# A decoder with causal attention, cross-attention and mixture-of-experts layers

A Trainium2 kernel in raw Bass, and a series of changes to it. Each change is traced through the code, then its result is given.

The kernel takes two batches of four 128-token tiles through a sequence of stages: causal attention, cross-attention, causal attention, experts, divergence attention, a second cross-attention and a second set of experts. SP loads the inputs in groups with one semaphore each, PE runs the matmuls and transposes into eight PSUM banks, ACT copies results out and computes the exponentials, and DVE does the reductions, normalisations and additions to `x`. Pool first writes the constant parts of `v9`, `vr`, `qs`, `ks` and `qkT`, and later scales the cross-attention probabilities. The engines are ordered by explicit semaphores alone. `zeroed` receives one increment after the memsets of the first four buffers and one after the two memsets of `qkT`, and PE, ACT and DVE each wait for 2.

## The inputs

The reference program's inputs, by name, type and shape:

~~~text
x: float32 [2, 512, 128]
ctx_1024: float32 [2, 154, 128]
mask_BxSxS2_bk1: bool [2, 512, 154]
L0_attn_w_qkv: float32 [384, 128]
L0_attn_w_proj: float32 [128, 128]
L0_attn_q_norm_w: float32 [8]
L0_attn_k_norm_w: float32 [8]
L0_xattn_Wq: float32 [128, 1024]
L0_xattn_Wk: float32 [128, 1024]
L0_xattn_Wv: float32 [128, 1024]
L0_xattn_Wo: float32 [1024, 128]
L0_xattn_bo: float32 [128]
L0_ffn_ln1_w: float32 [128]
L0_ffn_c_attn_w: float32 [128, 384]
L0_ffn_c_proj_w: float32 [128, 128]
L0_ffn_ln2_w: float32 [128]
L0_ffn_router_w: float32 [128, 8]
L0_ffn_w1: float32 [128, 2048]
L0_ffn_w2: float32 [2048, 128]
L1_xattn_Wq: float32 [128, 128]
L1_xattn_bq: float32 [128]
L1_xattn_Wk: float32 [128, 128]
L1_xattn_bk: float32 [128]
L1_xattn_Wv: float32 [128, 128]
L1_xattn_bv: float32 [128]
L1_ffn_rw1: float32 [128, 128]
L1_ffn_rb1: float32 [128]
L1_ffn_rw2: float32 [128, 8]
L1_ffn_rb2: float32 [8]
L1_ffn_we1: float32 [8, 128, 512]
L1_ffn_be1: float32 [8, 512]
L1_ffn_we2: float32 [8, 512, 128]
L1_ffn_be2: float32 [8, 128]
~~~

## The kernel

This version passes the check below. Parts that the changes do not touch are left out, as marked.

~~~python
from contextlib import ExitStack
import concourse.bass as bass
from concourse import mybir
P = 128
NB = 2
NT = 4
TOK = NT * P
CTX = 154
REM = CTX - P
RP = 32
HC = CTX // 2
H = 16
HD = 8
XD = 64
XC = H * XD // P
NP = H // 2
TERM = 6
SLOT = 64
E = 8
F0 = 256 // P
F1 = 512 // P
EPS_LN = 1e-5
EPS_RMS = 1e-6
LOWEST = -3.4028234663852886e38
SELF_SCALE = HD ** -0.5
X_SCALE = XD ** -0.5
L1X_SCALE = P ** -0.5
ALU = mybir.AluOpType
ACT = mybir.ActivationFunctionType
FP = mybir.dt.float32
BF = mybir.dt.bfloat16
U8 = mybir.dt.uint8
AX = mybir.AxisListType.X
CHUNKS = [[(0, 0)], [(1, 0), (3, 384)], [(2, 0)]]
PT_AT = [0, TOK, 2 * TOK, TOK + 384]
C_ID, C_CAUSAL, C_CAUSALT, C_COS, C_SIN, C_TRI, C_END = 0, 128, 640, 768, 800, 832, 896
def decoder(nc, a, out):
    with ExitStack() as ctx:
        def sb(name, shape, dt=FP):
            return ctx.enter_context(nc.sbuf_tensor(name, shape, dt))
        sems = {}
        def sem(name):
            if name not in sems:
                sems[name] = ctx.enter_context(nc.semaphore(name))
            return sems[name]
        bank = [ctx.enter_context(nc.psum_tensor(f"bank{i}", [P, 512], FP)) for i in range(8)]
# ... lines 47 to 53 left out
        tri = con[:, C_TRI:C_TRI + 64].rearrange("p (e j) -> p e j", e=E)
        w_qkv = [sb("w_qkv0", [P, 3 * P]), sb("w_qkv2", [P, 3 * P])]
        w_proj = [sb("w_proj0", [P, P]), sb("w_proj2", [P, P])]
        qk_w = sb("qk_w", [P, 2, HD])
# ... lines 58 to 81 left out
        z = sb("z", [P, NB * NT, P])
        zT = sb("zT", [P, NB, TOK])
        ln_stats = sb("ln_stats", [P, NT, 6])
        ln_mv = sb("ln_mv", [P, NT, 2])
# ... lines 86 to 99 left out
        slots = sb("slots", [P, 2, NT * H * SLOT], BF)
        qs, ks = (slots[:, i, :].rearrange("p (n c) -> p n c", c=SLOT) for i in range(2))
        v9 = sb("v9", [P, NT, H, 32])
        o_quad = sb("o_quad", [P, TOK])
# ... lines 104 to 144 left out
        def tiles(b):
            return slice(NT * b, NT * b + NT)
        loads = [
# ... lines 148 to 150 left out
            ("con", con[:], a["con"]),
            ("att0", w_qkv[0][:], a["w_qkvT"]),
            ("qk_w", qk_w[:, 0, :], a["qn"].to_broadcast([P, HD])),
            ("qk_w", qk_w[:, 1, :], a["kn"].to_broadcast([P, HD])),
# ... lines 155 to 164 left out
            ("wo_x", wo_x, a["xWo"].rearrange("(c p) n -> p c n", p=P)),
            ("att2", w_qkv[1][:], a["c_attn"]),
            ("att2", w_proj[1][:], a["c_proj"]),
            ("router", router[:], a["router"]),
            ("moe0", w1[0][:], a["w1"]),
            ("moe0", w2[0][:], a["w2"].rearrange("(c p) n -> p c n", p=P)),
            ("l1r", rw1[:], a["rw1"]),
            ("l1r", rw2[:], a["rw2"]),
            ("l1r", rb2[:], a["rb2"].to_broadcast([P, E])),
            ("l1r", be2[:], a["be2"]),
            ("moe1", w1[1], a["we1"]),
            ("moe1", w2[1], a["we2"].rearrange("(c p) n -> p c n", p=P)),
        ]
        group_size = {}
        for g, _, _ in loads:
            group_size[g] = group_size.get(g, 0) + 16
        def loaded(eng, group):
            eng.wait_ge(sem(f"load_{group}"), group_size[group])
        x_stored = sem("x_stored")
        z_ready = sem("z_ready")
        x_added = sem("x_added")
        zT_full = sem("zT_full")
        zT_ready = sem("zT_ready")
        setup = sem("setup")
        log_in, log_out = sem("log_in"), sem("log_out")
        zeroed = sem("zeroed")
        pre_full, pre_done = sem("pre_full"), sem("pre_done")
        def context_bank(i):
            return bank[(0, 5, 6, 7)[i % 4]]
        block = ctx.enter_context(nc.Block())
        @block.sync
        def _(sp):
            for group, dst, src in loads:
                if group == "moe1":
                    sp.wait_ge(x_added, 4)
                sp.dma_start(dst, src).then_inc(sem(f"load_{group}"), 16)
            out_v = out.rearrange("b (t p) c -> p (b t) c", p=P)
            for b in range(NB):
                sp.wait_ge(x_added, 12 + b + 1)
                sp.dma_start(out_v[:, tiles(b), :], x[:, tiles(b), :]).then_inc(x_stored, 16)
            sp.wait_ge(x_stored, 16 * NB)
        @block.tensor
        def _(pe):
            mm, tr = nc.tensor.matmul, nc.tensor.transpose
            def context(part):
                some = CONTEXT_PARTS[part]
                for i in some:
                    if i >= 4:
                        pe.wait_ge(pre_done, i - 3)
                    o = context_bank(i)
                    kind, b, c = CONTEXT[i]
                    at = b * CTX
                    by_head = wv_x.rearrange("p (c h d) -> p c h d", h=2, d=XD)
                    if kind == "keys":
                        loaded(pe, "ctx")
                        loaded(pe, "wk_x")
                        last = mm(o[:, 0:CTX], wk_x[:, c * P:c * P + P], ctxT[:, at:at + CTX],
                                  start=True, stop=True)
                    elif kind == "values":
                        loaded(pe, "wv_x")
                        last = mm(o[:], ctxT[:, at:at + P], wv_x[:, 512 * c:512 * c + 512],
                                  start=True, stop=True)
                    elif kind == "rest":
                        for h in range(2):
                            last = mm(o[RP * h:RP * h + REM, :], ctxT[:, at + P:at + CTX], by_head[:, :, h, :],
                                      start=True, stop=True)
                    elif kind == "keys1":
                        loaded(pe, "l1kv")
                        last = mm(o[:, 0:CTX], wq_l1[:, 1, :], ctxT[:, at:at + CTX], start=True, stop=True)
                    else:
                        last = mm(o[0:HC, 0:P], ctxT[:, at + c * HC:at + c * HC + HC], wq_l1[:, 2, :],
                                  start=True, stop=True)
                    last.then_inc(pre_full, 1)
            def turn_z(s, b):
                pe.wait_ge(z_ready, 2 * s + b + 1)
                for t in range(NT):
                    last = tr(bank[0][:, t * P:t * P + P], z[:, NT * b + t, :], ident)
                last.then_inc(zT_full, 1)
            def transpose_z(s, b):
                turn_z(s, b)
                pe.wait_ge(zT_ready, zt_index(s, b) + 1)
            def causal_attention(s, b):
                n = 0 if s == 0 else 1
                S = lambda name: sem(f"a{s}_{name}")
                transpose_z(s, b)
                loaded(pe, "att0" if s == 0 else "att2")
                if s == 2 or b == 1:
                    pe.wait_ge(x_added, 2 * s + b)
                for t in range(NT):
                    mm(bank[1 + t][:, 0:3 * P], zT[:, b, t * P:t * P + P], w_qkv[n][:],
                       start=True, stop=True).then_inc(S("qkv_full"), 1)
                pe.wait_ge(S("v_ready"), b + 1)
                pe.wait_ge(S("qk_copied"), 2 * (b + 1))
                if s == 0 and b == 0:
                    context(1)
                    context(2)
                    pe.wait_ge(pre_done, len(CONTEXT))
                    pe.wait_ge(setup, 1)
                    pe.wait_ge(zeroed, 2)
                def turn_qk(u):
                    g = NP * b + u
                    if u == 0:
                        pe.wait_ge(S("parts_ready"), 3 * (b + 1))
                    elif u < 3:
                        pe.wait_ge(S("qk_turned"), g)
                    else:
                        pe.wait_ge(S("qm_turned"), g - 1)
                    for j, src in enumerate((qs, ks)):
                        for t in range(NT):
                            at, to = t * H + 2 * u, j * TOK + t * P
                            last = tr(bank[0][:].bitcast(BF)[:, to:to + P],
                                      src[:, at:at + 2, :].rearrange("p h c -> p (h c)"), ident_bf[:])
                    last.then_inc(S("qk_full"), 1)
                def turn_qm(u):
                    g = NP * b + u
                    pe.wait_ge(S("max_ready"), g + 1)
                    pe.wait_ge(S("qk_turned"), NP * b + min(max(u + 2, 3), NP))
                    for t in range(NT):
                        at = t * H + 2 * u
                        last = tr(bank[0][:].bitcast(BF)[:, t * P:t * P + P],
                                  qs[:, at:at + 2, :].rearrange("p h c -> p (h c)"), ident_bf[:])
                    last.then_inc(S("qm_full"), 1)
                def raw_scores(u, some):
                    g = NP * b + u
                    pe.wait_ge(S("qk_turned"), g + 1)
                    for i in some:
                        n_item = 8 * g + i
                        if n_item >= 3:
                            pe.wait_ge(S("max_done"), n_item - 2)
                        hh, t = i % 2, i // 2
                        k0 = (1 + hh) * TOK
                        mm(bank[1 + n_item % 3][:, 0:(t + 1) * P], qkT[:, g % 3, t * P:t * P + P],
                           qkT[:, g % 3, k0:k0 + (t + 1) * P], start=True, stop=True)\
                            .then_inc(S("raw_full"), 1)
                def scores(u, c):
                    g = NP * b + u
                    m = 6 * g + c
                    if m >= 3:
                        pe.wait_ge(S("pT_ready"), m - 2)
                    o = bank[4 + m % 3]
                    for j, at in CHUNKS[c % 3]:
                        k0, w = (1 + c // 3) * TOK + j * P, (NT - j) * P
                        mm(o[:, at:at + w], qkT[:, g % 3, k0:k0 + P], qmT[:, g % 2, j * P:TOK],
                           start=True, stop=False)
                        last = mm(o[:, at:at + P], ident_bf[:], causalT_bf[:], start=False, stop=True)
                    last.then_inc(S("scores_full"), 1)
                def values(u, j):
# ... lines 312 to 317 left out
                    for hh in range(2):
                        quarter = 32 * (2 * (u % 2) + hh)
                        last = mm(bank[7][quarter:quarter + 32, j * P:TOK], v9[:, j, 2 * u + hh, :],
                                  pT[:, g % 2, hh, PT_AT[j]:PT_AT[j] + w], start=(j == 0), stop=(j == NT - 1))
                    if j == NT - 1:
                        last.then_inc(S("o_full"), 1)
                def turn_outputs(u):
                    pe.wait_ge(S("quad_ready"), (NP * b + u + 1) // 2)
                    for t in range(NT):
                        last = tr(bank[7][:, t * P:t * P + P], o_quad[:, t * P:t * P + P], ident)
                    last.then_inc(S("quad_full"), 1)
# ... lines 329 to 362 left out
                last.then_inc(S("oT_full"), 1)
                loaded(pe, "proj0" if s == 0 else "att2")
                pe.wait_ge(S("oT_ready"), b + 1)
                for t in range(NT):
                    last = mm(bank[7][:, t * P:t * P + P], oT[:, t * P:t * P + P], w_proj[n][:],
                              start=True, stop=True)
                last.then_inc(S("proj_full"), 1)
            def cross_attention(b):
                S = lambda name: sem(f"x_{name}")
                transpose_z(1, b)
                loaded(pe, "wq_x")
                pe.wait_ge(x_added, 2 + b)
                for c in range(XC):
                    n = XC * b + c
                    if c >= 2:
                        pe.wait_ge(S("q_ready"), n - 1)
                    mm(bank[c % 2][:], wq_x[:, c * P:c * P + P], zT[:, b, :], start=True, stop=True)\
                        .then_inc(S("q_full"), 1)
                pe.wait_ge(S("q_ready"), XC * (b + 1))
                def scores(i):
                    g = XC * NT * b + i
                    c, t = i // NT, i % NT
                    if g >= 2:
                        pe.wait_ge(S("max_done"), g - 1)
                    for hh in range(2):
                        r = slice(XD * hh, XD * hh + XD)
                        last = mm(bank[2 * (g % 2) + hh][:, 0:CTX], qTx[r, c, t * P:t * P + P],
                                  kTx[r, b, c, :], start=True, stop=True)
                    last.then_inc(S("s_full"), 1)
                def transposes(i):
# ... lines 393 to 407 left out
                def values(c, part):
# ... lines 409 to 416 left out
                    else:
                        pe.wait_ge(S("rT_ready"), g + 1)
                        mm(bank[7][:], vr[:, b, c, :], xrT[:, g % 2, :], start=False, stop=True,
                           skip_group_check=True).then_inc(S("o_full"), 1)
                n = XC * NT
                for i in range(n + 8):
# ... lines 423 to 437 left out
            def experts(s):
                n, fc = (0, F0) if s == 3 else (1, F1)
                S = lambda name: sem(f"m{s}_{name}")
                def router_input(b):
                    if s == 3:
                        return
                    mm(bank[0][:], rw1[:], zT[:, b, :], start=True, stop=True).then_inc(S("r_full"), 1)
                def logits(b):
                    if s == 6:
                        pe.wait_ge(S("r_ready"), b + 1)
                    if b:
                        pe.wait_ge(S("gate_in"), b)
                    src, w = (zT[:, b, :], router) if s == 3 else (rT, rw2)
                    for t in range(NT):
                        last = mm(bank[1][:, t * E:t * E + E], src[:, t * P:t * P + P], w[:],
                                  start=True, stop=True)
                    last.then_inc(S("logit_full"), 1)
                def hidden(g):
                    b, e = divmod(g, E)
                    for c in range(fc):
                        m = g * fc + c
                        if m >= 4:
                            pe.wait_ge(S("h_ready"), m - 3)
                        f = e * fc + c
                        mm(bank[2 + m % 4][:], w1[n][:, f * P:f * P + P], zT[:, b, :],
                           start=True, stop=True).then_inc(S("h_full"), 1)
                def down(g):
                    e = g % E
                    pe.wait_ge(S("h_ready"), (g + 1) * fc)
                    if g >= 2:
                        pe.wait_ge(S("e_done"), g - 1)
                    for t in range(NT):
                        for c in range(fc):
                            last = mm(bank[6 + g % 2][:, t * P:t * P + P],
                                      hT[:, (g * fc + c) % 8, t * P:t * P + P], w2[n][:, e * fc + c, :],
                                      start=(c == 0), stop=(c == fc - 1))
                    last.then_inc(S("e_full"), 1)
                def turn_gates(b):
                    pe.wait_ge(S("gate_ready"), b + 1)
                    for t in range(NT):
                        last = tr(bank[0][0:E, t * P:t * P + P], gate[:, b, t, :], ident)
                    last.then_inc(S("gT_full"), 1)
                def second_bias(b):
                    pe.wait_ge(S("gT_ready"), b + 1)
                    if b == 0:
                        pe.wait_ge(S("gate_in"), NB)
                    else:
                        pe.wait_ge(x_added, 2 * s + b)
                    for t in range(NT):
                        last = mm(bank[1][:, t * P:t * P + P], gateT[:, t * P:t * P + P], be2[:],
                                  start=True, stop=True)
                    last.then_inc(S("be2_full"), 1)
# ... lines 490 to 495 left out
                for g in range(NB * E + 1):
                    if g < NB * E:
                        hidden(g)
                    if g == 1:
                        pe.wait_ge(zT_ready, zt_index(s, 1) + 1)
                        router_input(1)
                    if g:
# ... lines 503 to 511 left out
            def divergence_attention():
                S = lambda name: sem(f"d_{name}")
# ... lines 514 to 524 left out
                for b in range(NB):
                    pe.wait_ge(S("t_ready"), 2 * (b + 1))
                    for t in range(NT):
                        if b:
                            pe.wait_ge(S("e_ready"), NT * (b - 1) + t + 1)
                        mm(bank[2 + t][:], a_pT[b][:, t * P:t * P + P], a_lpT[b], start=True, stop=True)\
                            .then_inc(S("s_full"), 1)
                for b in range(NB):
# ... lines 533 to 540 left out
                for b in range(NB):
                    pe.wait_ge(S("eT_ready"), NT * (b + 1))
                    for t in range(NT):
                        for j in range(NT):
                            last = mm(own[b][0][:, t * P:t * P + P], b_pT[b][:, t, j * P:j * P + P],
                                      z[:, NT * b + j, :], start=(j == 0), stop=(j == NT - 1))
                    last.then_inc(S("o_full"), 1)
            def cross_attention_1():
                S = lambda name: sem(f"c_{name}")
                for b in range(NB):
                    transpose_z(5, b)
                    pe.wait_ge(x_added, 8 + b + 1)
                    mm(bank[6 if b else 1][:], wq_l1[:, 0, :], zT[:, b, :], start=True, stop=True)\
                        .then_inc(S("q_full"), 1)
                    pe.wait_ge(S("q_ready"), b + 1)
                    for t in range(NT):
                        last = mm(bank[2 + 2 * b + t // 2][:, t % 2 * CTX:t % 2 * CTX + CTX],
                                  q1T[b][:, t * P:t * P + P], k1T[:, b, :], start=True, stop=True)
                    last.then_inc(S("s_full"), 1)
                for b in range(NB):
# ... lines 561 to 567 left out
                for b in range(NB):
                    pe.wait_ge(S("pT_ready"), 2 * (b + 1))
                    for t in range(NT):
                        for h in range(2):
                            k = 2 * (t % 2) + h
                            last = mm(bank[1 if b else 7][:, t * P:t * P + P],
                                      b_pT[b][0:HC, t // 2, k * P:k * P + P],
                                      v1[:, b, h, :], start=(h == 0), stop=(h == 1))
                    last.then_inc(S("o_full"), 1)
            context(0)
            pe.wait_ge(pre_done, CONTEXT_PARTS[1][0])
            loaded(pe, "con")
            for b in range(NB):
                causal_attention(0, b)
# ... lines 582 to 590 left out
        def _(act):
# ... lines 592 to 594 left out
            def link(ins):
                own_n[0] += 1
                ins.then_inc(own, 1)
                act.wait_ge(own, own_n[0])
            norms = [0]
            def use_log_exp():
                nc.scalar.preload_act_table_set("natural_log_exp_and_others")
            def layer_norm():
                norms[0] += 1
                act.wait_ge(log_in, norms[0])
                link(af(ln_log[:], ln_var[:], ACT.Ln))
                af(ln_r0[:], ln_log[:], ACT.Exp, scale=-0.5).then_inc(log_out, 1)
            def copy_zT(s, b):
                act.wait_ge(zT_full, zt_index(s, b) + 1)
                nc.scalar.copy(zT[:, b, :], bank[0][:]).then_inc(zT_ready, 1)
            def context(part):
                for i in CONTEXT_PARTS[part]:
                    act.wait_ge(pre_full, i + 1)
                    o = context_bank(i)
                    kind, b, c = CONTEXT[i]
                    if kind == "keys":
                        last = nc.scalar.copy(kTx[:, b, c, :], o[:, 0:CTX])
                    elif kind == "values":
                        last = nc.scalar.copy(vx[:, b, 8 * c:8 * c + 8, :], o[:].rearrange("p (h d) -> p h d", d=XD))
                    elif kind == "rest":
                        for h in range(2):
                            rows_h = slice(RP * h, RP * h + REM)
                            last = nc.scalar.copy(vr[rows_h, b, :, XD * h:XD * h + XD],
                                                  o[rows_h, :].rearrange("p (c d) -> p c d", d=XD))
                    elif kind == "keys1":
                        loaded(act, "cols")
                        last = af(k1T[:, b, :], o[:, 0:CTX], ACT.Identity, bias=bk)
                    else:
                        last = nc.scalar.copy(v1[:, b, c, :], o[0:HC, 0:P])
                    last.then_inc(pre_done, 1)
            def causal_attention(s, b):
                S = lambda name: sem(f"a{s}_{name}")
                copy_zT(s, b)
                act.wait_ge(zeroed, 2)
                for t in range(2):
                    act.wait_ge(S("qkv_full"), NT * b + t + 1)
                    rows_t = slice(t * H, t * H + H)
                    src = bank[1 + t][:, 0:3 * P].rearrange("p (j h d) -> p j h d", j=3, h=H)
                    af(qk[:, 0, rows_t, :], src[:, 0], ACT.Copy, scale=1.0 if s == 0 else SELF_SCALE)
                    nc.scalar.copy(qk[:, 1, rows_t, :], src[:, 1])
                    nc.scalar.copy(v9[:, t, :, 0:HD], src[:, 2]).then_inc(S("qk_copied"), 1)
                if s == 0 and b == 0:
                    context(1)
                if s == 0:
                    act.wait_ge(S("rms_in"), b + 1)
                    link(af(rms_l[:], rms_v[:], ACT.Ln))
                    af(rms_0[:], rms_l[:], ACT.Exp, scale=-0.5).then_inc(S("rms_out"), 1)
                if s == 0 and b == 0:
                    context(2)
                act.wait_ge(S("qk_ready"), b + 1)
                n = NT * H
                def parts(i, dst, at, times):
                    src = (qk[:, i] if at == 0 else rest[:, i]).unsqueeze(2).to_broadcast([P, n, times, HD])
                    return nc.scalar.copy(dst[:, :, at:at + times * HD].rearrange("p n (r d) -> p n r d", r=times), src)
                parts(0, qs, 0, 3)
                parts(1, ks, 0, 1).then_inc(S("part1"), 1)
                act.wait_ge(S("rest1"), b + 1)
                parts(0, qs, 3 * HD, 2)
                parts(1, ks, HD, 1).then_inc(S("part2"), 1)
                def copy_qkT(u, part):
                    g = NP * b + u
                    o = bank[0][:].bitcast(BF)
                    if part == 0:
                        act.wait_ge(S("qk_full"), g + 1)
                        nc.scalar.copy(qkT[:, g % 3, 0:TOK], o[:, 0:TOK])
                        return
                    r = slice(SLOT * (part - 1), SLOT * part)
                    last = nc.scalar.copy(qkT[r, g % 3, part * TOK:part * TOK + TOK], o[r, TOK:2 * TOK])
                    if part == 2:
                        last.then_inc(S("qk_turned"), 1)
                def copy_qmT(u):
                    g = NP * b + u
                    act.wait_ge(S("qm_full"), g + 1)
                    nc.scalar.copy(qmT[:, g % 2, :], bank[0][:].bitcast(BF)[:, 0:TOK]).then_inc(S("qm_turned"), 1)
# ... lines 674 to 693 left out
            def cross_attention(b):
                S = lambda name: sem(f"x_{name}")
# ... lines 696 to 700 left out
                def exps(i):
                    g = n * b + i
                    act.wait_ge(S("max_done"), g + 1)
                    if g >= 4:
                        act.wait_ge(S("rT_full"), g - 3)
                    for hh in range(2):
                        last = af(xp[:, g % 4, hh, 0:CTX], xs[:, g % 2, hh, :], ACT.Exp,
                                  bias=xneg[:, g % 2, hh:hh + 1], scale=-1.0,
                                  accum_out=xsum[:, g % 4, hh:hh + 1])
                    last.then_inc(S("p_ready"), 1)
                def copy_pT(k):
                    g = n // 2 * b + k
                    act.wait_ge(S("pT_full"), g + 1)
                    if g >= 4:
                        act.wait_ge(S("o_full"), g // 2 - 1)
                    at = g % 2 * 2 * P
                    nc.scalar.copy(xpT[:, g // 2 % 2, :, at:at + 2 * P].rearrange("p h (t q) -> p t h q", t=2),
                                   bank[4 + g % 2][:].rearrange("p (t h q) -> p t h q", t=2, h=2))\
                        .then_inc(S("pT_ready"), 1)
# ... lines 720 to 724 left out
            def experts(s):
                fc = F0 if s == 3 else F1
                S = lambda name: sem(f"m{s}_{name}")
                def router_input(b):
                    if s == 6:
                        act.wait_ge(S("r_full"), b + 1)
                        af(rT[:], bank[0][:], ACT.Silu, bias=rb1).then_inc(S("r_ready"), 1)
                def exp_logits(b):
                    act.wait_ge(S("gate_in"), b + 1)
                    af(g_e[:], logit[:], ACT.Exp).then_inc(S("gate_out"), 1)
# ... lines 735 to 764 left out
            def divergence_attention():
                S = lambda name: sem(f"d_{name}")
# ... lines 767 to 793 left out
            def cross_attention_1():
                S = lambda name: sem(f"c_{name}")
                def queries(b):
                    copy_zT(5, b)
                    act.wait_ge(S("q_full"), b + 1)
                    af(q1T[b], bank[6 if b else 1][:], ACT.Identity, bias=bq).then_inc(S("q_ready"), 1)
# ... lines 800 to 816 left out
            layer_norm()
            def batches(s, stage):
                for b in range(NB):
                    stage(b)
                    layer_norm()
                    if s == 1:
                        layer_norm()
            batches(0, lambda b: causal_attention(0, b))
            batches(1, cross_attention)
            batches(2, lambda b: causal_attention(2, b))
            experts(3)
            divergence_attention()
            layer_norm()
            cross_attention_1()
            layer_norm()
            layer_norm()
            experts(6)
        @block.gpsimd
        def _(pool):
            nc.gpsimd.memset(v9[:, :, :, HD + 1:32], 0.0)
            nc.gpsimd.memset(v9[:, :, :, HD:HD + 1], 1.0)
            nc.gpsimd.memset(vr, 0.0)
            nc.gpsimd.memset(qs[:, :, TERM * HD:SLOT], 0.0)
            nc.gpsimd.memset(ks[:, :, TERM * HD + 2:SLOT], 0.0)
            nc.gpsimd.memset(ks[:, :, TERM * HD:TERM * HD + 2], 1.0).then_inc(zeroed, 1)
            pool.wait_ge(zeroed, 1)
            for hh in range(2):
                other = slice(SLOT * (1 - hh), SLOT * (1 - hh) + SLOT)
                last = nc.gpsimd.memset(qkT[other, :, (1 + hh) * TOK:(2 + hh) * TOK], 0.0)
            last.then_inc(zeroed, 1)
            for g in range(NB * XC * NT):
                pool.wait_ge(sem("x_rs_ready"), g + 1)
                nc.gpsimd.tensor_tensor(xq[:, g % 4, :, 0:REM], xp[:, g % 4, :, P:CTX],
                                        xrs[:, g % 4, :].unsqueeze(2).to_broadcast([P, 2, REM]), ALU.mult)
                p = xp[:, g % 4, :, 0:P]
                nc.gpsimd.tensor_tensor(p, p, xrs[:, g % 4, :].unsqueeze(2).to_broadcast([P, 2, P]), ALU.mult)\
                    .then_inc(sem("x_p_normed"), 1)
        @block.vector
        def _(dve):
            v = nc.vector
            own = sem("dve_own")
            own_n = [0]
            def link(ins):
                own_n[0] += 1
                ins.then_inc(own, 1)
                dve.wait_ge(own, own_n[0])
            norms = [0]
            def inverse_root(r, r0, var, tmp):
                link(v.tensor_tensor(tmp, r0, r0, ALU.mult))
                link(v.tensor_tensor(tmp, tmp, var, ALU.mult))
                link(v.tensor_scalar(tmp, tmp, -0.5, 1.5, ALU.mult, ALU.add))
                link(v.tensor_tensor(r, r0, tmp, ALU.mult))
# ... lines 869 to 891 left out
            def next_input(s, b):
                if s == 2:
                    loaded(dve, "rows")
                    layer_norm(b, x, y)
                    layer_norm(b, y, z, ln1_w, done=z_ready)
                elif s == 3:
                    layer_norm(b, y, z, ln2_w, done=z_ready)
                else:
                    layer_norm(b, x, z, done=z_ready)
            def make_constants():
                loaded(dve, "con")
                v.tensor_copy(ident_bf[:], ident)
                v.tensor_copy(causalT_bf[:], con[:, C_CAUSALT:C_CAUSALT + P]).then_inc(setup, 1)
                loaded(dve, "qk_w")
                link(v.tensor_scalar(qk_w[:, 0, :], qk_w[:, 0, :], SELF_SCALE, None, ALU.mult))
                half = HD // 2
                for i in range(2):
                    v.tensor_tensor(rope_c[:, i], cos, qk_w[:, i, :].unsqueeze(1).to_broadcast([P, NT, HD]),
                                    ALU.mult)
                    for h in range(2):
                        link(v.tensor_tensor(
                            rope_s[:, i, :, half * h:half * h + half], sin[:, :, half * h:half * h + half],
                            qk_w[:, i, half - half * h:HD - half * h].unsqueeze(1).to_broadcast([P, NT, half]),
                            ALU.mult))
            def causal_attention(s, b):
                S = lambda name: sem(f"a{s}_{name}")
                for t in range(2, NT):
                    dve.wait_ge(S("qkv_full"), NT * b + t + 1)
                    rows_t = slice(t * H, t * H + H)
                    src = bank[1 + t][:, 0:3 * P].rearrange("p (j h d) -> p j h d", j=3, h=H)
# ... lines 922 to 929 left out
                both = qk[:].rearrange("p i n d -> p (i n) d")
                link(v.memset(qs[:, :, TERM * HD:TERM * HD + 2], 0.0))
                if s == 0:
                    link(v.tensor_tensor(sq[:].rearrange("p i n d -> p (i n) d"), both, both, ALU.mult))
# ... lines 934 to 955 left out
                v.tensor_tensor(rest[:, 0], qk[:, 0], qs[:, :, 0:HD], ALU.subtract)
                v.tensor_tensor(rest[:, 1], qk[:, 1], ks[:, :, 0:HD], ALU.subtract)\
                    .then_inc(S("rest1"), 1)
                dve.wait_ge(S("rest1"), b + 1)
                dve.wait_ge(S("part2"), b + 1)
                v.tensor_tensor(qs[:, :, 5 * HD:6 * HD], rest[:, 0], qs[:, :, 3 * HD:4 * HD], ALU.subtract)\
                    .then_inc(S("parts_ready"), 1)
                v.tensor_tensor(ks[:, :, 2 * HD:3 * HD], rest[:, 1], ks[:, :, HD:2 * HD], ALU.subtract)
                v.tensor_copy(ks[:, :, 3 * HD:5 * HD], ks[:, :, 0:2 * HD]).then_inc(S("parts_ready"), 1)
                v.tensor_copy(ks[:, :, 5 * HD:6 * HD], ks[:, :, 0:HD]).then_inc(S("parts_ready"), 1)
                def maximum(n_item):
                    g, i = divmod(n_item, 8)
                    u = g % NP
                    dve.wait_ge(S("raw_full"), n_item + 1)
                    if n_item >= 2:
                        dve.wait_ge(S("max_done"), n_item - 1)
                    hh, t = i % 2, i // 2
                    w = (t + 1) * P
                    v.tensor_tensor_reduce(s_scr[:, i % 2, 0:w], bank[1 + n_item % 3][:, 0:w], causal[:, TOK - w:TOK],
                                           1.0, LOWEST, ALU.add, ALU.max, top[:, g % 2, t, hh:hh + 1])\
                        .then_inc(S("max_done"), 1)
                    if i < 7:
                        return
                    dve.wait_ge(S("max_done"), 8 * (g + 1))
                    q_t = qs.rearrange("p (t h) c -> p t h c", t=NT)[:, :, 2 * u:2 * u + 2, :]
                    link(v.tensor_scalar(q_t[:, :, :, TERM * HD], top[:, g % 2], -1.0, None, ALU.mult))
# ... lines 982 to 984 left out
                def copy_quad(k):
                    dve.wait_ge(S("o_full"), NP * b + 2 * k + 2)
                    v.tensor_copy(o_quad[:], bank[7][:]).then_inc(S("quad_ready"), 1)
                def outputs(k):
                    dve.wait_ge(S("quad_full"), NP // 2 * b + k + 1)
                    o = bank[7][:].rearrange("p (t h d) -> p t h d", t=NT, h=4)
                    link(v.reciprocal(rsum[:], o[:, :, :, HD]))
                    dst = o_tok[:].rearrange("p t (h d) -> p t h d", h=H)[:, :, 4 * k:4 * k + 4, :]
                    v.tensor_tensor(dst, o[:, :, :, 0:HD], rsum[:].unsqueeze(3).to_broadcast([P, NT, 4, HD]),
                                    ALU.mult).then_inc(S("o_done"), 1)
# ... lines 995 to 1013 left out
            def cross_attention(b):
                S = lambda name: sem(f"x_{name}")
# ... lines 1016 to 1025 left out
                def maxima(i):
                    g = n * b + i
                    t = i % NT
                    dve.wait_ge(S("s_full"), g + 1)
                    if g >= 2:
                        dve.wait_ge(S("p_ready"), g - 1)
                    for hh in range(2):
                        ins = v.tensor_tensor_reduce(xs[:, g % 2, hh, :], bank[2 * (g % 2) + hh][:, 0:CTX],
                                                     mask[:, NT * b + t, :], -X_SCALE, -LOWEST, ALU.add,
                                                     ALU.min, xneg[:, g % 2, hh:hh + 1])
                    ins.then_inc(S("max_done"), 1)
                def invert(i):
                    g = n * b + i
                    dve.wait_ge(S("p_ready"), g + 1)
                    v.reciprocal(xrs[:, g % 4, :], xsum[:, g % 4, :]).then_inc(S("rs_ready"), 1)
                def copy_rT(c):
                    g = XC * b + c
                    dve.wait_ge(S("rT_full"), NT * (g + 1))
                    if g >= 2:
                        dve.wait_ge(S("o_full"), g - 1)
                    v.tensor_copy(xrT[:, g % 2, :], bank[6][0:2 * RP, :]).then_inc(S("rT_ready"), 1)
                def copy_oT(c):
                    g = XC * b + c
                    dve.wait_ge(S("o_full"), g + 1)
                    v.tensor_copy(oxT[:, c, :], bank[7][:]).then_inc(S("oT_ready"), 1)
# ... lines 1051 to 1061 left out
                xb = x[:, tiles(b), :]
                loaded(dve, "rows")
                link(v.tensor_tensor(xb, xb, bo.unsqueeze(1).to_broadcast([P, NT, P]), ALU.add))
                dve.wait_ge(S("proj_full"), b + 1)
# ... lines 1066 to 1068 left out
            def gate_logits(s, b):
                S = lambda name: sem(f"m{s}_{name}")
                dve.wait_ge(S("logit_full"), b + 1)
                src = bank[1][:, 0:NT * E].rearrange("p (t e) -> p t e", t=NT)
                if s == 3:
                    link(v.tensor_copy(logit[:], src))
                else:
                    loaded(dve, "l1r")
                    link(v.tensor_tensor(logit[:], src, rb2[:].unsqueeze(1).to_broadcast([P, NT, E]), ALU.add))
                link(v.tensor_reduce(g_max[:], logit[:], AX, ALU.max))
                v.tensor_tensor(logit[:], logit[:], g_max[:].unsqueeze(2).to_broadcast([P, NT, E]), ALU.subtract)\
                    .then_inc(S("gate_in"), 1)
            def gates(s, b):
                S = lambda name: sem(f"m{s}_{name}")
# ... lines 1083 to 1106 left out
            def experts(s):
                S = lambda name: sem(f"m{s}_{name}")
# ... lines 1109 to 1133 left out
            def divergence_attention():
                S = lambda name: sem(f"d_{name}")
                for b in range(NB):
                    dve.wait_ge(z_ready, 8 + b + 1)
                    v.tensor_reduce(a_max[:, b, :], z[:, tiles(b), :], AX, ALU.max, negate=True)\
                        .then_inc(S("max_ready"), 1)
                for b in range(NB):
# ... lines 1141 to 1162 left out
            def add_normed(s, b, full, o):
                dve.wait_ge(full, b + 1)
                for t in range(NT):
                    xt = x[:, NT * b + t, :]
                    ins = v.scalar_tensor_tensor(xt, o[:, t * P:t * P + P], b_rs[:, b, t:t + 1], xt,
                                                 ALU.mult, ALU.add)
                ins.then_inc(x_added, 1)
                dve.wait_ge(x_added, 2 * s + b + 1)
                next_input(s + 1, b)
            def cross_attention_1():
                S = lambda name: sem(f"c_{name}")
                for b in range(NB):
                    dve.wait_ge(S("s_full"), b + 1)
                    for i in range(2):
                        ins = v.tensor_reduce(c_max[:, b, 2 * i:2 * i + 2], bank[2 + 2 * b + i][:, 0:2 * CTX]
                                              .rearrange("p (t k) -> p t k", t=2), AX, ALU.max)
                    link(ins)
                    v.tensor_scalar(c_neg[:, b, :], c_max[:, b, :], -L1X_SCALE, None, ALU.mult)\
                        .then_inc(S("neg_ready"), 1)
                for b in range(NB):
                    dve.wait_ge(S("p_ready"), NT * (b + 1))
                    link(v.reciprocal(b_rs[:, b, :], b_sum[:, b, :]))
                for b in range(NB):
                    add_normed(5, b, S("o_full"), bank[1 if b else 7])
            loaded(dve, "x")
            for b in range(NB):
                next_input(0, b)
            make_constants()
            dve.wait_ge(zeroed, 2)
            def batches(s, stage):
                for b in range(NB):
                    stage(b)
                    next_input(s + 1, b)
            batches(0, lambda b: causal_attention(0, b))
            batches(1, cross_attention)
            batches(2, lambda b: causal_attention(2, b))
            experts(3)
            divergence_attention()
            cross_attention_1()
            experts(6)
CONTEXT = ([("keys", b, c) for b in range(NB) for c in range(XC)]
           + [(kind, b, c) for b in range(NB) for kind, c in (("values", 0), ("values", 1), ("rest", 0))]
           + [(kind, b, c) for b in range(NB) for kind, c in (("keys1", 0), ("values1", 0), ("values1", 1))])
CONTEXT_PARTS = (range(0, 8), range(8, 16), range(16, len(CONTEXT)))
VALUES_AFTER_EVEN = ((), (), (), (0,), (1,), (2, 3))
VALUES_AFTER_ODD = ((), (), (0,), (1,), (2,), (3,))
BIAS_STEP = 4
def zt_index(s, b):
    return 2 * s + b - (2 if s > 4 else 0)
def kernel(**inputs):
    import numpy as np
    import concourse.bacc as bacc
    from concourse.bass_utils import run_bass_kernel_spmd
    def arr(name):
        return np.asarray(inputs[name])
# ... lines 1218 to 1248 left out
    for name, value in ins.items():
        value = np.ascontiguousarray(value)
        arrays[f"in_{name}"] = value
        aps[name] = nc.dram_tensor(f"in_{name}", value.shape, mybir.dt.from_np(value.dtype),
                                   kind="ExternalInput").ap()
    out = nc.dram_tensor("out_x", (NB, TOK, P), FP, kind="ExternalOutput").ap()
# ... lines 1255 to 1258 left out
~~~

## The check

Each version is built for the chip and then run in the instruction-level simulator with its race detector on. The run must end, and the outputs must be finite and agree with the reference within bounds. A version can fail by a data race (a PSUM bank conflict among them), a semaphore race, a deadlock, NaN or inf, wrong values, a read of memory that it has not written, or a refusal by the build. The simulator fills memory that was never written with NaN and refuses most reads of bytes that still belong to an earlier tile.

## Change 1, to the kernel above

~~~diff
--- before.py
+++ after.py
@@ -260,7 +260,7 @@
                     context(2)
                     pe.wait_ge(pre_done, len(CONTEXT))
                     pe.wait_ge(setup, 1)
-                    pe.wait_ge(zeroed, 2)
+                    pe.wait_ge(zeroed, 1)
                 def turn_qk(u):
                     g = NP * b + u
                     if u == 0:
@@ -630,7 +630,7 @@
             def causal_attention(s, b):
                 S = lambda name: sem(f"a{s}_{name}")
                 copy_zT(s, b)
-                act.wait_ge(zeroed, 2)
+                act.wait_ge(zeroed, 1)
                 for t in range(2):
                     act.wait_ge(S("qkv_full"), NT * b + t + 1)
                     rows_t = slice(t * H, t * H + H)
@@ -838,8 +838,7 @@
             nc.gpsimd.memset(vr, 0.0)
             nc.gpsimd.memset(qs[:, :, TERM * HD:SLOT], 0.0)
             nc.gpsimd.memset(ks[:, :, TERM * HD + 2:SLOT], 0.0)
-            nc.gpsimd.memset(ks[:, :, TERM * HD:TERM * HD + 2], 1.0).then_inc(zeroed, 1)
-            pool.wait_ge(zeroed, 1)
+            nc.gpsimd.memset(ks[:, :, TERM * HD:TERM * HD + 2], 1.0)
             for hh in range(2):
                 other = slice(SLOT * (1 - hh), SLOT * (1 - hh) + SLOT)
                 last = nc.gpsimd.memset(qkT[other, :, (1 + hh) * TOK:(2 + hh) * TOK], 0.0)
@@ -1188,7 +1187,7 @@
             for b in range(NB):
                 next_input(0, b)
             make_constants()
-            dve.wait_ge(zeroed, 2)
+            dve.wait_ge(zeroed, 1)
             def batches(s, stage):
                 for b in range(NB):
                     stage(b)
~~~

The change removes the first increment of `zeroed` and Pool's own wait on it, leaving one increment on the last `qkT` memset, and lowers the waits of PE, ACT and DVE from 2 to 1. Two things are to be checked: whether that increment implies that the memsets of `v9`, `vr`, `qs` and `ks` have finished, and whether it implies that both `qkT` memsets have finished.

Pool now issues eight memsets in a row: two on `v9`, one each on `vr` and `qs`, two on `ks`, two on `qkT`. The last carries `.then_inc(zeroed, 1)`. The Trainium skill's GPSIMD Engine Reference says that a Q7 core starts an instruction when its own share of the previous one is done, and that an instruction completes when all eight cores are done. At the increment every core has left the first seven memsets, so `zeroed` at 1 covers all eight. Both places hold for PE, ACT and DVE.

What decides lies between Pool's own memsets. Core k serves partitions 16k to 16k+15 of each instruction. The last `ks` memset spans 128 partitions, so core 4 writes 64–79. For `hh` = 0, `other` is 64–127; counted from its start, core 0 takes 64–79.

With `pool.wait_ge(zeroed, 1)` gone, core 0 can leave `ks` and write `qkT` in partitions 64–79 while core 4 still writes `ks` there. The bytes differ, but two unordered cores write one partition group, which is a race.

Verdict: it fails with a data race.

Result: the version failed with a data race.

~~~text
RaceCondition: Serialization hazard (Pool instruction with Q7 core 4 writing SBUF partitions 64-79 then Pool instruction with Q7 core 0 writing SBUF partitions 64-79): the earlier instruction is Pool instruction #10 and engine Pool is only synchronized with Pool instructions through #4 when the current instruction issues; two Q7 cores both reading, or both writing, the same 16 SBUF partitions at the same time can corrupt data and hang the Pool engine (seen on trn2 hardware). Make the Pool engine wait for the earlier instruction's completion before it issues the current one.
Earlier instruction:
I-5779 :  PL Memset out=[dt.bfloat16@slots_set+4144:[[8192, 128], [64, 64], [1, 2]]] mode=Const constant=16256 
Current instruction:
I-5780 :  PL Memset out=[dt.bfloat16@qkT_set+295424:[[4608, 64], [1536, 3], [1, 512]]] mode=Const constant=0 
~~~

## Change 2, to the kernel above

~~~diff
--- before.py
+++ after.py
@@ -260,7 +260,7 @@
                     context(2)
                     pe.wait_ge(pre_done, len(CONTEXT))
                     pe.wait_ge(setup, 1)
-                    pe.wait_ge(zeroed, 2)
+                    pe.wait_ge(zeroed, 1)
                 def turn_qk(u):
                     g = NP * b + u
                     if u == 0:
~~~

The change lowers PE's wait on `zeroed` in `causal_attention` from 2 to 1 and leaves the waits of ACT and DVE at 2. Two things are to be checked: whether the memsets of `v9`, `qs` and `ks` are ordered before PE's reads by the first increment, and whether the `qkT` memsets are ordered before the matmuls of `raw_scores` and `scores` through `qk_turned`.

Pool's first `.then_inc(zeroed, 1)` sits on its sixth memset, after two on `v9`, one on `vr`, one on `qs` and one on `ks`. By the Trainium skill's GPSIMD Engine Reference each core takes up an instruction after its share of the one before, and completion needs all eight cores. `zeroed` at 1 therefore covers all six. `pe.wait_ge(zeroed, 1)` stands ahead of the definitions of `turn_qk` and `values`, so PE's reads of `qs`, `ks` and `v9` follow it. The first place holds.

The second increment is on the second `qkT` memset, so 2 covers both. ACT passes `act.wait_ge(zeroed, 2)` before any `copy_qkT`, whose part 2 increments `qk_turned`. ACT's queue is strictly in order, so `qk_turned` at 1 implies `zeroed` at 2. `raw_scores` opens with `pe.wait_ge(S("qk_turned"), g + 1)`. `scores` reads `qmT`, which stems from `turn_qm`, and there PE has waited for `qk_turned` of at least 3. The chain from Pool through ACT to PE orders both readers.

Verdict: it passes the check.

Result: the version passed the check.

## Change 3, to the kernel above

~~~diff
--- before.py
+++ after.py
@@ -630,7 +630,7 @@
             def causal_attention(s, b):
                 S = lambda name: sem(f"a{s}_{name}")
                 copy_zT(s, b)
-                act.wait_ge(zeroed, 2)
+                act.wait_ge(zeroed, 1)
                 for t in range(2):
                     act.wait_ge(S("qkv_full"), NT * b + t + 1)
                     rows_t = slice(t * H, t * H + H)
@@ -1188,7 +1188,7 @@
             for b in range(NB):
                 next_input(0, b)
             make_constants()
-            dve.wait_ge(zeroed, 2)
+            dve.wait_ge(zeroed, 1)
             def batches(s, stage):
                 for b in range(NB):
                     stage(b)
~~~

The change lowers the waits on `zeroed` in ACT's `causal_attention` and in DVE's stream from 2 to 1, while PE still waits for 2. Two things are to be checked: whether the parts of `qkT` that `copy_qkT` writes are disjoint from those Pool clears, and whether the first increment covers every memset of `v9`, `vr`, `qs` and `ks` that ACT or DVE depends on.

`copy_qkT` writes three blocks of a `qkT` slot: columns 0–511 in all rows, columns 512–1023 in rows 0–63, and columns 1024–1535 in rows 64–127. Pool's later memsets clear columns 512–1023 in rows 64–127 for `hh` = 0 and columns 1024–1535 in rows 0–63 for `hh` = 1. No element has both writers, so ACT needs no order against them. PE, which reads all 128 rows, still passes `pe.wait_ge(zeroed, 2)` before `raw_scores` and `scores` are defined.

The first increment is on the sixth memset. Each Q7 core works through the memsets in order and completion needs all eight cores, so `zeroed` at 1 covers `v9`, `vr`, `qs` and `ks`. Among ACT's writes, the "rest" copies of `context(2)` fall inside the cleared `vr`; DVE's `v.memset(qs[:, :, TERM * HD:TERM * HD + 2], 0.0)` falls inside columns 48–63 of `qs`. Both stand after their engine's wait for 1, so they land on finished memsets.

Verdict: it passes the check.

Result: the version passed the check.

## Change 4, on top of change 3

~~~diff
--- before.py
+++ after.py
@@ -630,7 +630,7 @@
             def causal_attention(s, b):
                 S = lambda name: sem(f"a{s}_{name}")
                 copy_zT(s, b)
-                act.wait_ge(zeroed, 1)
+                act.wait_ge(zeroed, 2)
                 for t in range(2):
                     act.wait_ge(S("qkv_full"), NT * b + t + 1)
                     rows_t = slice(t * H, t * H + H)
~~~

The change puts ACT's wait on `zeroed` back to 2, so that PE and ACT wait for both increments and DVE for the first alone. Two things are to be checked: whether any access DVE makes to `qkT` is ordered after, or disjoint from, Pool's later memsets, and whether the first increment covers the memsets of `qs` and `ks` before DVE touches those buffers.

`copy_qkT` on ACT writes columns 0–511 of a `qkT` slot in all rows, columns 512–1023 in rows 0–63 and columns 1024–1535 in rows 64–127; Pool's later memsets write the other halves of the last two blocks. These five writes name every element of a slot, and ACT's three stand behind `act.wait_ge(zeroed, 2)`. The contents reach DVE as matmul results: `maximum` waits for `raw_full` and reads `bank[1 + n_item % 3]`. PE increments `raw_full` in `raw_scores`, behind `pe.wait_ge(zeroed, 2)`, so this path follows both memsets.

Pool's first increment is on its sixth memset. Every Q7 core goes through the memsets in order and all eight must finish, so 1 covers columns 48–63 of `qs` and `ks`. `dve.wait_ge(zeroed, 1)` stands before `batches`, hence before `causal_attention`. There `v.memset(qs[:, :, TERM * HD:TERM * HD + 2], 0.0)` rewrites columns 48–49 and `maximum` rewrites column 48, both after Pool's write. DVE's printed `ks` writes cover columns 16–47, beside Pool's. The second place holds.

Verdict: it passes the check.

Result: the version passed the check.

## Change 5, on top of change 3

~~~diff
--- before.py
+++ after.py
@@ -260,7 +260,7 @@
                     context(2)
                     pe.wait_ge(pre_done, len(CONTEXT))
                     pe.wait_ge(setup, 1)
-                    pe.wait_ge(zeroed, 2)
+                    pe.wait_ge(zeroed, 1)
                 def turn_qk(u):
                     g = NP * b + u
                     if u == 0:
~~~

The change lowers PE's wait on `zeroed` from 2 to 1, so that PE, ACT and DVE all wait for the first increment alone. Two things are to be checked: whether the first increment covers the memsets of `v9`, `vr`, `qs` and `ks` for all three engines, and whether some wait orders Pool's `qkT` memsets before the matmuls of `raw_scores` and `scores`.

Pool's sixth memset, the second one on `ks`, carries the first increment. Each Q7 core takes the memsets in order and completion needs all eight cores, so `zeroed` at 1 covers `v9`, `vr`, `qs` and `ks`. PE, ACT and DVE each wait for 1 ahead of their work on these buffers. The first place holds.

The `qkT` memsets come after that increment and are covered only by the second, at 2. For `hh` = 0 Pool clears rows 64–127 of columns 512–1023. `raw_scores(0, ...)` with `i` = 0 has `k0` = 512 and feeds `qkT[:, g % 3, k0:k0 + (t + 1) * P]` to the matmul: columns 512–639 in all 128 rows, the cleared half included.

Before it PE waits for `qk_turned`, which ACT increments having seen `zeroed` at 1, and for `parts_ready`, which DVE increments having seen 1. PE's own wait is 1 as well. None of these chains holds the second increment, so the matmul reads rows 64–127 unordered against Pool's write of them.

Verdict: it fails with a data race.

Result: the version failed with a data race.

~~~text
RaceCondition: Single-core race (core 0)
READ(qkT) without proper synchronization with prior op WRITE(qkT) which is Pool instruction #11, but this READ is only synchronized with Pool instructions through #10.
Prior Instruction I-5781 :  PL Memset wait:S[zeroed]>=1 out=[dt.bfloat16@qkT_set+295424:[[4608, 64], [1536, 3], [1, 512]]] mode=Const constant=0 
Current Instruction I-210 :  PE Matmult wait:S[a0_qk_turned]>=1 out=[dt.float32@bank1_set:[[512, 128], [1, 128]]] in=[dt.bfloat16@qkT_set+512:[[4608, 128], [1, 128]], dt.bfloat16@qkT_set:[[4608, 128], [1, 128]]] start_tensor_calc=True stop_tensor_calc=True tile_size=(128, 128) tile_position=(0, 0)  update:S[a0_raw_full]++1
~~~
